# A change to a kernel

A Trainium2 kernel in raw Bass. Each change is traced through the code before it is run; then its result is given, and at the end why.

## The inputs

From the reference program:

~~~python
kernel_name = 'mk_decoder_postln_d1_seqx_r8_e80d7c'
~~~

The reference program's inputs, by name, type and shape:

~~~text
x: float32 [8, 256, 128]
ctx_1024: float32 [8, 256, 128]
L0_attn_ln_scale: float32 [128]
L0_attn_ln_bias: float32 [128]
L0_attn_qkv_kernel: float32 [128, 3, 1024]
L0_attn_out_kernel: float32 [1024, 128]
L0_xattn_Wq: float32 [128, 128]
L0_xattn_Wk: float32 [128, 128]
L0_xattn_Wv: float32 [128, 128]
L0_xattn_gru_wih: float32 [384, 128]
L0_xattn_gru_whh: float32 [384, 128]
L0_xattn_gru_bih: float32 [384]
L0_xattn_gru_bhh: float32 [384]
L0_xattn_slot_norm_w: float32 [128]
L0_xattn_input_norm_w: float32 [128]
L0_ffn_w_g: float32 [128, 8]
L0_ffn_c_fc: float32 [8, 128, 512]
L0_ffn_c_proj: float32 [8, 512, 128]
~~~

## The kernel

This version passes the check below. Parts that the changes do not touch are left out, as marked.

~~~python
from contextlib import ExitStack
import concourse.bass as bass
from concourse import mybir
F32 = mybir.dt.float32
BF16 = mybir.dt.bfloat16
I32 = mybir.dt.int32
U32 = mybir.dt.uint32
ALU = mybir.AluOpType
ACT = mybir.ActivationFunctionType
AX = mybir.AxisListType
P = 128
B8 = 8
S, B, D = 8, 256, 128
N = S * B
T = N // P
H, DH = 16, 64
HP = H // 2
SG = 4
GL = T // SG
QB = 32
ITERS = 3
E, TOPK, F = 8, 2, 512
CAP = int(TOPK * 1.25 * N / E)
CAP += CAP % 2
CT = CAP // P
NT = E * CT
FC = F // P
NOWHERE = 1 << 20
OFF = -1.0e30
NEG_INF = -1.0e9
LN_EPS, RMS_EPS, SUM_EPS, OUT_EPS = 1e-6, 1e-6, 1e-6, 1e-5
def build(nc, x, ctx_in, ln_scale, ln_bias, qkv_w, out_w, Wq, Wk, Wv, wih, whh, bih, bhh,
          slot_w, input_w, w_g, c_fc, c_proj, out):
    with ExitStack() as ctx:
        def sb(name, shape, dt=F32):
            return ctx.enter_context(nc.sbuf_tensor(name, shape, dt))
        def sem(name):
            return ctx.enter_context(nc.semaphore(name))
        ps = ctx.enter_context(nc.psum_tensor("ps", [P, 8, 512], F32))
        xg = sb("xg", [P, T, D])
        ctx_t = sb("ctx_t", [P, T, D])
        wqkv = sb("wqkv", [P, 3 * H * DH])
        wo = sb("wo", [P, HP, D])
        x1T = sb("x1T", [P, N])
        x1n = sb("x1n", [P, T, D])
        h = wqkv[:, 0:N].rearrange("p (t d) -> p t d", t=T)
        kq = sb("kq", [P, N])
        vp = sb("vp", [P, T, D])
        ident = sb("ident", [P, P])
        full_mask = sb("full_mask", [P, P])
        mask = sb("mask", [P, QB])
        ones_b = sb("ones_b", [P, P], BF16)
        not_before = sb("not_before", [P, P], BF16)
        zeros = sb("zeros", [P, 8 * D])
        lnv = sb("lnv", [P, 8])
        st = sb("st", [P, T, 6])
        mv = sb("mv", [P, T, 2])
        var = sb("var", [P, T])
        rs = sb("rs", [P, T])
        rt = sb("rt", [P, T])
        xn = sb("xn", [P, GL, D])
        lnT = sb("lnT", [P, GL * P])
        pool_a = sb("pool_a", [P, HP * 512])
        pool_k = sb("pool_k", [P, HP * GL * 2 * P])
        pool_v = sb("pool_v", [P, GL * H * DH])
        pool_p = sb("pool_p", [P, 2 * H * P])
        qT = pool_a[:, :].rearrange("p (h n) -> p h n", h=HP)
        kz = pool_k[:, :].rearrange("p (h g z n) -> p h g z n", h=HP, g=GL, z=2)
        v = pool_v[:, :].rearrange("p (g n) -> p g n", g=GL)
        pbd = pool_p[:, :].rearrange("p (r h n) -> p r h n", r=2, h=H)
# ... lines 71 to 99 left out
        at = [0]
        def carve(pool, n):
            at[0] += n
            assert at[0] <= pool.shape[1], at[0]
            return pool[:, at[0] - n:at[0]]
        e_m = carve(pool_k, 1024).rearrange("p (r m k) -> p r m k", r=2, m=2)
        vr = carve(pool_k, 4 * (D + 1)).rearrange("p (r m d) -> p r m d", r=2, m=2)
        upd = carve(pool_k, 512).rearrange("p (r t d) -> p r t d", r=2, t=2)
        updT = carve(pool_k, 512).rearrange("p (r n) -> p r n", r=2)
        trz = carve(pool_k, 1024).rearrange("p (r t d) -> p r t d", r=2, t=2)
        new = carve(pool_k, 512).rearrange("p (r t d) -> p r t d", r=2, t=2)
        sn = carve(pool_k, 512).rearrange("p (r t d) -> p r t d", r=2, t=2)
        tmp = carve(pool_k, 256).rearrange("p (t d) -> p t d", t=2)
        tmp2 = carve(pool_k, 256).rearrange("p (t d) -> p t d", t=2)
        sq_out = carve(pool_k, 8 * D)
        n_mx = sb("n_mx", [P, 2, 2])
        den = sb("den", [P, 2, 2])
        r_sum = sb("r_sum", [P, 2])
        x2 = pool_v[:, 0:T * D].rearrange("p (t c) -> p t c", t=T)
        QN = TOPK * T
        hot_lo = pool_p[:, 0:QN * P // 2].bitcast(BF16).rearrange("p (q l) -> p q l", l=P)
        rows_hi = pool_a[:, 0:QN * NT].bitcast(BF16).rearrange("p (q l) -> p q l", l=2 * NT)
        wts_hi = pool_a[:, QN * NT:QN * NT * 5 // 2].bitcast(BF16).rearrange("p (q l) -> p q l", l=3 * NT)
        at[0] = 0
        xe = carve(pool_k, 2 * CAP).rearrange("p (r j c) -> p r j c", r=2, j=CT)
        xeT = carve(pool_k, 2 * CAP).rearrange("p (r n) -> p r n", r=2)
        hT = carve(pool_k, 2 * FC * CAP).rearrange("p (r f n) -> p r f n", r=2, f=FC)
        eo = pool_a[:, 0:2 * CAP].rearrange("p (r j d) -> p r j d", r=2, j=CT)
        tile_hot = pool_v[:, T * D:T * D + QN * NT // 2].bitcast(BF16).rearrange("p (q l) -> p q l", l=NT)
        part = [xg, ctx_t]
        row_i = sb("row_i", [P, TOPK * T + 1], I32)
        row_f = sb("row_f", [P, TOPK * T + 1])
        iota_pi = sb("iota_pi", [P, P], I32)
        iota_p = sb("iota_p", [P, P])
        slot_hi = sb("slot_hi", [P, TOPK * T], I32)
        slot_lo = sb("slot_lo", [P, TOPK * T], I32)
        hi_f = sb("hi_f", [P, TOPK * T])
        lo_f = sb("lo_f", [P, TOPK * T])
        wt = sb("wt", [P, TOPK * T])
        t_row = sb("t_row", [P, NT])
        t_wt = sb("t_wt", [P, NT])
        t_tmp = sb("t_tmp", [P, NT])
        w_cut = sb("w_cut", [P, 3, TOPK * T], BF16)
        t_dst = sb("t_dst", [P, NT], I32)
        t_src = sb("t_src", [P, NT], I32)
        iota_i = sb("iota_i", [P, E], I32)
        iota_e = sb("iota_e", [P, E])
# ... lines 147 to 162 left out
        x2_rows = nc.dram_tensor("x2_rows", [N, D], F32, kind="Internal").ap()
        results = nc.dram_tensor("results", [TOPK * N, D], F32, kind="Internal").ap()
# ... lines 165 to 180 left out
        cT_full, cT_free, kq_full, kq_free, v_full, v_free = (sem(n) for n in ("cT_full", "cT_free", "kq_full", "kq_free", "v_full", "v_free"))
        x1_ready, x1T_full, x1T_free, h0_full, h0_free, x1n_ready = (sem(n) for n in (
            "x1_ready", "x1T_full", "x1T_free", "h0_full", "h0_free", "x1n_ready"))
        (sn_ready, t12_full, snh_ready, sB_full, negmax, exB, vr_ready, u_full, upd_ready, t3_full, updT_ready,
         g_full, rz_ready, npre_ready, new_ready, h_ready) = (sem(n) for n in (
             "sn_ready", "t12_full", "snh_ready", "sB_full", "negmax", "exB", "vr_ready", "u_full", "upd_ready",
             "t3_full", "updT_ready", "g_full", "rz_ready", "npre_ready", "new_ready", "h_ready"))
        r_zeroed, x2_stored, rows_a, rows_b, wts_ready, rows_full, wts_full, wts_kept, dst_ready, src_ready = (sem(n) for n in (
            "r_zeroed", "x2_stored", "rows_a", "rows_b", "wts_ready", "rows_full", "wts_full", "wts_kept", "dst_ready", "src_ready"))
        sum_ready, x2_scale, x2_low, x2_high, lg_kept = (sem(n) for n in ("sum_ready", "x2_scale", "x2_low", "x2_high", "lg_kept"))
        halves_added, y_sums = sem("halves_added"), sem("y_sums")
        lo_ready, hi_ready = sem("lo_ready"), sem("hi_ready")
        x2T_full, x2T_free, lg_full = (sem(n) for n in ("x2T_full", "x2T_free", "lg_full"))
        hot_ready, rank_full, top_ready, expt_ready = (sem(n) for n in (
            "hot_ready", "rank_full", "top_ready", "expt_ready"))
        ld_xe0, ld_xe1, ld_we0, ld_we1 = (sem(n) for n in ("ld_xe0", "ld_xe1", "ld_we0", "ld_we1"))
        ld_xe, ld_we = [ld_xe0, ld_xe1], [ld_we0, ld_we1]
        xeT_full, xeT_free, fc_full, gelu_done, pr_full, eo_ready, returned0, returned1 = (sem(n) for n in (
            "xeT_full", "xeT_free", "fc_full", "gelu_done", "pr_full", "eo_ready", "returned0", "returned1"))
        returned = [returned0, returned1]
        ld_part = [sem(f"ld_part{q}") for q in range(4)]
        y_ready, y_act = sem("y_ready"), sem("y_act")
        stored = sem("stored")
        block = ctx.enter_context(nc.Block())
        B0_ITEMS = 1 + HP + GL
        B1_ITEMS = HP + GL
        def b0_item(sg, k):
            return B0_ITEMS * sg + k
        def b1_item(sg, k):
            return B1_ITEMS * sg + k
        def wait(eng, s, value):
            if not (isinstance(value, int) and value <= 0):
                eng.wait_ge(s, value)
        def quarter(tiles, j):
            return tiles[:, 8 * (j % 2) + j // 2:8 * (j % 2) + j // 2 + 7:2, :]
        BLOCKS = ITERS * B8
        @block.sync
        def _(sp):
            def load_tokens(g0, g1, loaded):
                for g in range(g0, g1):
                    sp.dma_start(xg[:, g, :], x[:, g * 16:(g + 1) * 16, :].rearrange("s l c -> l s c")
                                 ).then_inc(loaded, 16)
            load_tokens(0, GL, ld_x)
            sp.dma_start(wqkv[:, :], qkv_w.rearrange("c t k -> c (t k)")).then_inc(ld_w, 16)
            load_tokens(GL, T, ld_x_rest)
            sp.dma_start(wo[:, :, :], out_w.rearrange("(h k) c -> k h c", k=P)).then_inc(ld_wo, 16)
            sp.dma_start(ctx_t[:, :, :], ctx_in.rearrange("s (t p) c -> p (s t) c", p=P)).then_inc(ld_ctx, 16)
            for k, w in enumerate((Wq, Wk, Wv)):
                sp.dma_start(w_nat[:, k, :], w).then_inc(ld_small, 16)
            sp.dma_start(w_nat[:, 3:6, :], wih.rearrange("(g p) c -> p g c", p=P)).then_inc(ld_small, 16)
            sp.dma_start(w_nat[:, 6:9, :], whh.rearrange("(g p) c -> p g c", p=P)).then_inc(ld_small, 16)
            for k in range(3):
                sp.dma_start(b_rows[k:k + 1, 0, :], bih.rearrange("(a n) -> a n", a=1)).then_inc(ld_bias, 16)
                sp.dma_start(b_rows[k:k + 1, 1, :], bhh.rearrange("(a n) -> a n", a=1)).then_inc(ld_bias, 16)
            sp.dma_start(wg[:, :], w_g).then_inc(ld_bias, 16)
            sp.wait_ge(zeroed, 4)
            for a in range(TOPK * N // (P * 8)):
                sp.dma_start(results[a * P * 8:(a + 1) * P * 8, :].rearrange("(p j) c -> p j c", j=8),
                             zeros[:, :].rearrange("p (j c) -> p j c", j=8)).then_inc(r_zeroed, 16)
            def load_weights(e, r, reuse):
                if reuse:
                    sp.wait_ge(pr_full, e - 1)
                sp.dma_start(cfc[:, r, :], c_fc[e]).then_inc(ld_we[r], 16)
                sp.dma_start(cpr[:, r, :, :], c_proj[e].rearrange("(f p) d -> p f d", p=P)).then_inc(ld_we[r], 16)
            load_weights(0, 0, False)
            load_weights(1, 1, False)
            for half in range(2):
                sp.wait_ge(x2_high if half else x2_low, 2)
                sp.dma_start(x2_rows[half * N // 2:(half + 1) * N // 2, :].rearrange("(t p) c -> p t c", p=P),
                             x2[:, half * T // 2:(half + 1) * T // 2, :]).then_inc(x2_stored, 16)
            for e in range(2, E):
                load_weights(e, e % 2, True)
            for r in range(2):
                sp.wait_ge(returned[r], 16 * NT // 2)
            for q in range(4):
                for k in range(TOPK):
                    sp.dma_start(part[k][:, 4 * q:4 * q + 4, :],
                                 results[k * N + q * 512:k * N + (q + 1) * 512, :].rearrange("(t p) c -> p t c", p=P)
                                 ).then_inc(ld_part[q], 16)
            out_t = out.rearrange("s (t p) c -> p (s t) c", p=P)
            for q in range(4):
                sp.wait_ge(y_act if q < 2 else y_ready, q % 2 + 1)
                sp.dma_start(out_t[:, 4 * q:4 * q + 4, :], h[:, 4 * q:4 * q + 4, :]).then_inc(stored, 16)
            sp.wait_ge(stored, 64)
        @block.gpsimd
        def _(pool):
            pool.memset(ident[:, :], 0.0).then_inc(consts, 1)
            pool.memset(full_mask[:, :], 0.0).then_inc(consts, 1)
            pool.wait_ge(consts, 2)
            pool.affine_select(out=ident[:, :], in_=ident[:, :], compare_op=ALU.not_equal, fill=1.0,
                               base=0, pattern=[[-1, P]], channel_multiplier=1).then_inc(consts, 1)
            pool.affine_select(out=full_mask[:, :], in_=full_mask[:, :], compare_op=ALU.is_ge, fill=OFF,
# ... lines 273 to 292 left out
            def link(count, ins):
                ins.then_inc(pool_link, 1)
                pool.wait_ge(pool_link, count)
# ... lines 296 to 300 left out
            pool.wait_ge(consts, 15)
            link(5, pool.tensor_scalar(b_part[:, :], b_cut[:, :], ident[0:3, 0:1], None, ALU.mult))
            for k in (1, 2):
                link(4 * k + 2, pool.tensor_tensor(b_sum[:, :], b_sum[:, :], b_cut[:, :], ALU.subtract))
                link(4 * k + 3, pool.tensor_copy(b_cut[:, :], b_sum[:, :]))
                link(4 * k + 4, pool.tensor_scalar(b_one[:, :], b_cut[:, :], ident[0:3, k:k + 1], None, ALU.mult))
                link(4 * k + 5, pool.tensor_tensor(b_part[:, :], b_part[:, :], b_one[:, :], ALU.add))
            pool.tensor_copy(bias[0:3, :], b_part[:, :]).then_inc(biases, 1)
# ... lines 309 to 313 left out
            for j in range(4):
                pool.wait_ge(h0_free, j + 1)
                pool.tensor_copy(quarter(x1n, j), quarter(h, j)).then_inc(x1n_ready, 1)
            def second_sum(b):
                pool.wait_ge(h_ready, BLOCKS - B8 + b + (2 if b < 2 else 1))
                hb = h[:, 2 * b:2 * b + 2, :]
                pool.tensor_tensor(hb, hb, x1n[:, 2 * b:2 * b + 2, :], ALU.add).then_inc(sum_ready, 1)
            for b in range(5):
                second_sum(b)
            pool.wait_ge(x2_scale, 1)
            for t in range(T // 2):
                last = pool.tensor_scalar(x2[:, t, :], h[:, t, :], mv[:, t, 0:1], rs[:, t:t + 1], ALU.subtract, ALU.mult)
                if t % 4 == 3:
                    last.then_inc(x2_low, 1)
                if t == 1:
                    second_sum(5)
                if t == 5:
                    second_sum(6)
            pool.wait_ge(hi_ready, 1)
            pool.tensor_tensor(rows_hi[:, :, 0:NT], tile_hot, row_f[:, 0:QN].unsqueeze(2).to_broadcast([P, QN, NT]),
                               ALU.mult).then_inc(rows_a, 1)
            def fetch(e, r):
                if e >= 2:
                    pool.wait_ge(xeT_full, e - 1)
                for j in range(CT):
                    c = e * CT + j
                    pool.indirect_dma_start(xe[:, r, j, :], None, x2_rows[:, :],
                                            bass.IndirectOffsetOnAxis(t_src[:, c:c + 1], 0),
                                            bounds_check=N - 1, oob_is_err=False).then_inc(ld_xe[r], 16)
            def send_back(e, r):
                pool.wait_ge(eo_ready, e + 1)
                for j in range(CT):
                    c = e * CT + j
                    pool.indirect_dma_start(results[:, :], bass.IndirectOffsetOnAxis(t_dst[:, c:c + 1], 0),
                                            eo[:, r, j, :], None, bounds_check=TOPK * N - 1, oob_is_err=False
                                            ).then_inc(returned[r], 16)
            pool.wait_ge(x2_stored, 32)
            pool.wait_ge(src_ready, 1)
            fetch(0, 0)
            fetch(1, 1)
            pool.wait_ge(r_zeroed, 16 * TOPK * N // (P * 8))
            pool.wait_ge(dst_ready, 1)
            for e in range(E):
                if e + 2 < E:
                    fetch(e + 2, e % 2)
                send_back(e, e % 2)
            for q in range(4):
                pool.wait_ge(ld_part[q], 32)
                pool.tensor_tensor(xg[:, 4 * q:4 * q + 4, :], xg[:, 4 * q:4 * q + 4, :], ctx_t[:, 4 * q:4 * q + 4, :], ALU.add
                                   ).then_inc(halves_added, 1)
        @block.tensor
        def _(pe):
            def turn_tokens(sg):
                pe.wait_ge(xn_ready, sg + 1)
                wait(pe, b0_free, b0_item(sg, 0))
                for g in range(GL):
                    last = pe.transpose(ps[:, 0, g * P:(g + 1) * P], xn[:, g, :], ident[:, :])
                last.then_inc(b0_full, 1)
            def project(sg):
                for hp in range(HP):
                    pe.wait_ge(b0_free, b0_item(sg, 1 + hp))
                    pe.matmul(ps[:, 0, :], wqkv[:, hp * P:(hp + 1) * P], lnT[:, :], start=True, stop=True
                              ).then_inc(b0_full, 1)
                    wait(pe, b1_free_dve, b1_item(sg, hp))
                    wait(pe, b1_free_act, HP * sg + hp)
                    pe.matmul(ps[:, 1, :], wqkv[:, (HP + hp) * P:(HP + hp + 1) * P], lnT[:, :],
                              start=True, stop=True).then_inc(b1_full, 1)
            def values(sg):
                for g in range(GL):
                    pe.wait_ge(b0_free, b0_item(sg, 1 + HP + g))
                    pe.matmul(ps[:, 0, :], lnT[:, g * P:(g + 1) * P], wqkv[:, 2 * H * DH:2 * H * DH + 512],
                              start=True, stop=True).then_inc(b0_full, 1)
                    pe.wait_ge(b1_free_dve, b1_item(sg, HP + g))
                    if g == 0:
                        pe.wait_ge(b1_free_act, HP * sg + HP)
                    pe.matmul(ps[:, 1, :], lnT[:, g * P:(g + 1) * P], wqkv[:, 2 * H * DH + 512:3 * H * DH],
                              start=True, stop=True).then_inc(b1_full, 1)
            def scores(sg, first, g):
# ... lines 392 to 396 left out
                for half in range(2):
                    if not (first and g == 0):
                        pe.wait_ge(s_free1 if half else s_free0, n)
                    for k in range(4):
# ... lines 401 to 405 left out
            def weigh(sg, g, first):
# ... lines 407 to 410 left out
                for half in range(2):
                    if not (first and g == 0):
                        pe.wait_ge(ctx1 if half else ctx0, n)
                        if half == 1:
# ... lines 415 to 421 left out
            def output(n):
                pe.wait_ge(ld_wo, 16)
                pe.wait_ge(ctx0, n + 1)
                pe.wait_ge(ctx1, n + 1)
                for hp in range(HP):
                    last = pe.matmul(ps[:, 7, 0:P], ctxT[:, hp, :], wo[:, hp, :], start=(hp == 0), stop=(hp == HP - 1))
                last.then_inc(o_full, 1)
            def supergroup(sg, first, final):
                project(sg)
                if not first:
                    weigh(sg - 1, 2, False)
                scores(sg, first, 0)
                if not first:
                    output(GL * sg - 2)
                    weigh(sg - 1, 3, False)
                scores(sg, first, 1)
                if not first:
                    output(GL * sg - 1)
                values(sg)
                weigh(sg, 0, first)
                scores(sg, first, 2)
                if final:
                    turn_weights()
                else:
# ... lines 446 to 450 left out
            def turn_weights():
                pe.wait_ge(ld_small, 16 * 5)
                pe.wait_ge(b0_free, b0_item(SG, 0))
                pe.matmul(ps[:, 0, 0:P], w_nat[:, 1, :], w_nat[:, 0, :], start=True, stop=True)
                for k in range(2, 5):
                    last = pe.transpose(ps[:, 0, (k - 1) * P:k * P], w_nat[:, k, :], ident[:, :])
                last.then_inc(turned_w, 1)
                pe.wait_ge(b1_free_dve, b1_item(SG, 0))
                for k in range(5, 9):
                    last = pe.transpose(ps[:, 1, (k - 5) * P:(k - 4) * P], w_nat[:, k, :], ident[:, :])
                last.then_inc(turned_w, 1)
            def turn_context(q):
                pe.wait_ge(c_scaled, q + 1)
                if q < 2:
                    pe.wait_ge(w_done_dve, 3)
                    pe.wait_ge(w_done_act, 3)
                else:
                    pe.wait_ge(cT_free, q - 1)
                for k in range(4):
                    last = pe.transpose(ps[:, q % 2, k * P:(k + 1) * P], ctx_t[:, 4 * q + k, :], ident[:, :])
                last.then_inc(cT_full, 1)
            def turn_x1(q):
                pe.wait_ge(x1_ready, q + 1)
                if q < 2:
                    pe.wait_ge(cT_free, q + 3)
                else:
                    pe.wait_ge(x1T_free, q - 1)
                for k in range(4):
                    last = pe.transpose(ps[:, q % 2, k * P:(k + 1) * P], xg[:, 4 * q + k, :], ident[:, :])
                last.then_inc(x1T_full, 1)
# ... lines 481 to 512 left out
            for j in range(4):
# ... lines 514 to 520 left out
                for k in range(4):
                    t = 2 * (4 * (j % 2) + k) + j // 2
                    last = pe.transpose(ps[:, 4 + j, k * P:(k + 1) * P], x1T[:, t * P:(t + 1) * P], ident[:, :])
                last.then_inc(h0_full, 1)
            def turn_slots(n, b):
                pe.wait_ge(sn_ready, n + 1)
                wait(pe, snh_ready, n)
                for t in range(2):
                    pe.transpose(ps[:, 0, t * P:(t + 1) * P], sn[:, b % 2, t, :], ident[:, :])
                for t in range(2):
                    last = pe.transpose(ps[:, 0, (2 + t) * P:(3 + t) * P], h[:, 2 * b + t, :], ident[:, :])
                last.then_inc(t12_full, 1)
            def score_slots(n, b):
                pe.wait_ge(snh_ready, n + 1)
                wait(pe, exB, n)
                for m in range(2):
                    last = pe.matmul(ps[:, 1, m * 256:(m + 1) * 256], kq[:, (2 * b + m) * P:(2 * b + m + 1) * P],
                                     snh[:, b % 4, 0:256], start=True, stop=True)
                last.then_inc(sB_full, 1)
            def update_slots(n, b):
                pe.wait_ge(vr_ready, n + 1)
                pe.wait_ge(exB, n + 1)
                wait(pe, upd_ready, n)
                for t in range(2):
                    for m in range(2):
                        last = pe.matmul(ps[:, 2, t * 256:t * 256 + D + 1], e_m[:, b % 2, m, t * P:(t + 1) * P],
                                         vr[:, b % 2, m, :], start=(m == 0), stop=(m == 1))
                last.then_inc(u_full, 1)
            def turn_updates(n, b):
                pe.wait_ge(upd_ready, n + 1)
                wait(pe, updT_ready, n)
                for t in range(2):
                    last = pe.transpose(ps[:, 3, t * P:(t + 1) * P], upd[:, b % 2, t, :], ident[:, :])
                last.then_inc(t3_full, 1)
            def gates(n, b):
                pe.wait_ge(updT_ready, n + 1)
                wait(pe, npre_ready, n - 1)
                for t in range(2):
                    bank = ps[:, 4 + 2 * (b % 2) + t, :]
                    pe.matmul(bank, ones_b[:, :], bias[:, :], start=True, stop=False)
                    pe.matmul(bank[:, 0:3 * D], updT[:, b % 2, t * P:(t + 1) * P], w_ih[:, :], start=False, stop=False)
                    last = pe.matmul(bank[:, D:4 * D], snh[:, b % 4, 256 + t * P:256 + (t + 1) * P], w_hh[:, :],
                                     start=False, stop=True)
                last.then_inc(g_full, 1)
            def step(n, k):
                if 0 <= k < BLOCKS:
                    turn_updates(n, k % 8)
                if 0 <= k + 3 < BLOCKS:
                    turn_slots(n + 3, (k + 3) % 8)
                if 0 <= k + 2 < BLOCKS:
                    score_slots(n + 2, (k + 2) % 8)
                if 0 <= k + 1 < BLOCKS:
                    update_slots(n + 1, (k + 1) % 8)
                if 0 <= k < BLOCKS:
                    gates(n, k % 8)
            pe.wait_ge(biases, 1)
            pe.wait_ge(h0_free, 4)
            for k in range(-3, 3):
                step(k, k)
            with pe.Fori(0, ITERS - 1) as it:
                for k in range(3, 11):
                    step(8 * it + k, k)
            for k in range(8 * (ITERS - 1) + 3, BLOCKS):
                step(k, k)
            def turn_x2(q):
                pe.wait_ge(x2_high if q >= 2 else x2_low, q % 2 + 1)
                for k in range(4):
                    last = pe.transpose(ps[:, q, k * P:(k + 1) * P], x2[:, 4 * q + k, :], ident[:, :])
                last.then_inc(x2T_full, 1)
            def logits(t0, t1, bank):
                pe.wait_ge(x2T_free, t1 // 4)
                for t in range(t0, t1):
                    last = pe.matmul(ps[:, bank, t * E:(t + 1) * E], x1T[:, t * P:(t + 1) * P], wg[:, :],
                                     start=True, stop=True)
                last.then_inc(lg_full, 1)
# ... lines 596 to 605 left out
            pe.matmul(ps[:, 7, 0:256], not_before[:, :], hot_flat, start=True, stop=True).then_inc(rank_full, 1)
            pe.wait_ge(rows_a, 1)
            pe.wait_ge(rows_b, 1)
            for k in range(TOPK):
                pe.wait_ge(lo_ready, k + 1)
                for q in range(k * T, (k + 1) * T):
                    last = pe.matmul(ps[:, 4, 0:2 * NT], hot_lo[:, q, :], rows_hi[:, q, :], start=(q == 0),
                                     stop=(q == QN - 1))
            last.then_inc(rows_full, 1)
            def weights_table():
                pe.wait_ge(wts_ready, 1)
                for q in range(QN):
                    last = pe.matmul(ps[:, 6, 0:3 * NT], hot_lo[:, q, :], wts_hi[:, q, :], start=(q == 0),
                                     stop=(q == QN - 1))
                last.then_inc(wts_full, 1)
            def turn_expert(pair, r, e):
                pe.wait_ge(ld_xe[r], 16 * CT * pair + 16 * CT)
                wait(pe, xeT_free, e)
                if isinstance(e, int) and e == 0:
                    pe.wait_ge(x2T_free, 4)
                for j in range(CT):
                    bank, col = divmod(j * P, 512)
                    last = pe.transpose(ps[:, bank, col:col + P], xe[:, r, j, :], ident[:, :])
                last.then_inc(xeT_full, 1)
            def expand_expert(pair, r, e):
                pe.wait_ge(ld_we[r], 32 * pair + 32)
                pe.wait_ge(xeT_free, e + 1)
                for f in range(FC):
                    wait(pe, gelu_done, FC * e + f - 1)
                    b0 = 2 + 2 * (f % 2)
                    w = cfc[:, r, f * P:(f + 1) * P]
                    pe.matmul(ps[:, b0, :], w, xeT[:, r, 0:512], start=True, stop=True)
                    pe.matmul(ps[:, b0 + 1, 0:CAP - 512], w, xeT[:, r, 512:CAP], start=True, stop=True
                              ).then_inc(fc_full, 1)
            def reduce_expert(e, r):
                pe.wait_ge(gelu_done, FC * e + FC)
                wait(pe, eo_ready, e)
                if isinstance(e, int) and e == 0:
                    pe.wait_ge(wts_kept, 1)
                for j in range(CT):
                    bank, col = divmod(j * P, 512)
                    for f in range(FC):
                        last = pe.matmul(ps[:, 6 + bank, col:col + P], hT[:, r, f, j * P:(j + 1) * P], cpr[:, r, f, :],
                                         start=(f == 0), stop=(f == FC - 1))
                last.then_inc(pr_full, 1)
            def experts(pair, final):
                for r in range(2):
                    e = 2 * pair + r
                    expand_expert(pair, r, e)
                    if isinstance(e, int) and e == 0:
                        weights_table()
                    if not (final and r == 1):
                        turn_expert(pair + r, 1 - r, e + 1)
                    reduce_expert(e, r)
            turn_expert(0, 0, 0)
            experts(0, False)
            with pe.Fori(1, E // 2 - 1) as pair:
                experts(pair, False)
            experts(E // 2 - 1, True)
        @block.vector
        def _(dve):
            links = [0]
            def link(ins, base=None):
                links[0] += 1
                ins.then_inc(dve_link, 1)
                dve.wait_ge(dve_link, links[0] if base is None else base + links[0])
            def rsqrt(base, a, y, t, guess=True, steps=3):
                if guess:
                    link(dve.tensor_scalar(t.bitcast(I32), a.bitcast(I32), 1, None, ALU.logical_shift_right), base)
                    link(dve.tensor_scalar(y.bitcast(I32), t.bitcast(I32), -1.0, float(0x5F3759DF), ALU.mult, ALU.add),
                         base)
                for _ in range(steps):
                    link(dve.tensor_tensor(t, y, y, ALU.mult), base)
                    link(dve.scalar_tensor_tensor(t, t, -0.5, a, ALU.mult, ALU.mult), base)
                    link(dve.scalar_tensor_tensor(y, t, 1.5, y, ALU.add, ALU.mult), base)
            def stats(g0, g1, src, eps):
                if src is not None:
                    for g in range(g0, g1):
                        last = dve.bn_stats(st[:, g, :], src[:, g, :])
                    link(last)
                if eps is None:
                    return
                for g in range(g0, g1):
                    last = dve.bn_aggr(mv[:, g, :], st[:, g, :])
                link(last)
                link(dve.tensor_scalar(var[:, g0:g1], mv[:, g0:g1, 1], eps, None, ALU.add))
                rsqrt(None, var[:, g0:g1], rs[:, g0:g1], rt[:, g0:g1])
            def normalise_in(sg):
                wait(dve, b0_full, b0_item(sg - 1, 1))
                for g in range(GL):
                    n = GL * sg + g
                    last = dve.tensor_scalar(xn[:, g, :], xg[:, n, :], mv[:, n, 0:1],
                                             rs[:, n:n + 1] if isinstance(n, int) else rs[:, bass.ds(n, 1)],
                                             ALU.subtract, ALU.mult)
                last.then_inc(xn_ready, 1)
            def key_low(sg, hp):
                dve.wait_ge(b1_full, b1_item(sg, hp) + 1)
                dve.tensor_copy(kz[0:DH, hp, :, 0, :], ps[0:DH, 1, :].rearrange("p (g n) -> p g n", g=GL)
                                ).then_inc(b1_free_dve, 1)
            def value_high(sg, g):
                dve.wait_ge(b1_full, b1_item(sg, HP + g) + 1)
                dve.tensor_copy(v[:, g, 512:1024], ps[:, 1, :]).then_inc(b1_free_dve, 1)
            def diagonal(n, g, base):
                dve.wait_ge(s_full0, n + 1)
                src = ps[:, 2:4, :].rearrange("p b (h k) -> p (b h) k", h=4)
                for q in range(4):
                    r = slice(QB * q, QB * q + QB)
                    last = dve.tensor_tensor(sc[r, g % 2, 0:8, :], src[r, :, QB * q:QB * q + QB],
                                             mask[r, :].unsqueeze(1).to_broadcast([QB, 8, QB]), ALU.add)
                last.then_inc(s_free0, 1)
            def mask_high(n, g, base):
                dve.wait_ge(s_free1, n + 1)
                hi = sc[:, g % 2, 8:16, :]
                link(dve.tensor_tensor(hi, hi, mask[:, :].unsqueeze(1).to_broadcast([P, 8, QB]), ALU.add), base)
            def shift(n, g, base):
                link(dve.tensor_reduce(mx[:, :], sc[:, g % 2, :, :], AX.X, ALU.max), base)
                dve.tensor_tensor(sc[:, g % 2, :, :], sc[:, g % 2, :, :],
                                  mx[:, :].unsqueeze(2).to_broadcast([P, H, QB]), ALU.subtract).then_inc(shifted, 1)
            def divide(n, g, base):
                dve.wait_ge(exped, n + 1)
                link(dve.tensor_reduce(sm[:, :], pc[:, g % 2, :, :], AX.X, ALU.add), base)
                link(dve.reciprocal(sm[:, :], sm[:, :]), base)
                link(dve.tensor_tensor(pc[:, g % 2, :, :], pc[:, g % 2, :, :],
                                       sm[:, :].unsqueeze(2).to_broadcast([P, H, QB]), ALU.mult), base)
            def turn_blocks(n, g, reuse):
                if reuse:
                    dve.wait_ge(spread, n - 1)
                dve.transpose(pt[:, g % 2, :, :].rearrange("p h k -> p (h k)"),
                              pc[:, g % 2, :, :].rearrange("p h k -> p (h k)")).then_inc(probs, 1)
            def context_high(n):
                dve.wait_ge(pv1, n + 1)
                dve.tensor_copy(ctxT[:, 4:8, :], ps[:, 7, :].rearrange("p (h n) -> p h n", h=4)).then_inc(ctx1, 1)
            def residual(n):
                dve.wait_ge(o_full, n + 1)
                row = xg[:, n, :]
                dve.tensor_tensor(row, row, ps[:, 7, 0:P], ALU.add).then_inc(o_free, 1)
                dve.wait_ge(o_free, n + 1)
                return dve.bn_stats(st[:, n, :], row)
            def context_scale(part):
# ... lines 745 to 752 left out
                else:
                    rsqrt(None, c_var[:, :], c_r[:, :], c_rt[:, :], False, 2)
                    dve.tensor_copy(c_rt[:, :], c_r[:, :]).then_inc(c_rs, 1)
            def supergroup(sg, first, final, base):
                for hp in range(HP):
                    key_low(sg, hp)
                    if first and hp < 6:
                        if hp == 0:
                            dve.wait_ge(ld_x_rest, 16 * (T - GL))
# ... lines 762 to 837 left out
            PER = 5 * GL
# ... lines 839 to 848 left out
            def first_norm(g0, g1):
                stats(g0, g1, None, OUT_EPS)
                for g in range(g0, g1):
                    last = dve.tensor_scalar(xg[:, g, :], xg[:, g, :], mv[:, g, 0:1], rs[:, g:g + 1],
                                             ALU.subtract, ALU.mult)
                    if g % 4 == 3:
                        last.then_inc(x1_ready, 1)
# ... lines 856 to 864 left out
            def squares(t, i):
                return dve.tensor_tensor_reduce(sq_out[:, i * D:i * D + D], h[:, t, :], h[:, t, :], 1.0, 0.0,
                                                ALU.mult, ALU.add, sq[:, t:t + 1])
            def slot_scale(t0, t1, base):
                link(dve.tensor_scalar(var[:, t0:t1], sq[:, t0:t1], 1.0 / D, RMS_EPS, ALU.mult, ALU.add), base)
                rsqrt(base, var[:, t0:t1], r_h[:, t0:t1], rt[:, t0:t1])
            def normalise_slots(n, b):
                wait(dve, t12_full, n - 1)
                dve.tensor_tensor(sn[:, b % 2, :, :], h[:, 2 * b:2 * b + 2, :],
                                  r_h[:, 2 * b:2 * b + 2].unsqueeze(2).to_broadcast([P, 2, D]), ALU.mult
                                  ).then_inc(sn_ready, 1)
            def maxima(n, b):
                dve.wait_ge(sB_full, n + 1)
                wait(dve, exB, n - 1)
                dve.tensor_reduce(n_mx[:, b % 2, :], ps[:, 1, :].rearrange("p (m k) -> p m k", m=2), AX.X, ALU.max,
                                  negate=True).then_inc(negmax, 1)
            def scale_values(n, b, base):
                dve.wait_ge(exB, n + 1)
                wait(dve, u_full, n - 1)
                link(dve.reciprocal(vr[:, b % 2, :, D:D + 1], den[:, b % 2, :].unsqueeze(2)), base)
                dve.tensor_tensor(vr[:, b % 2, :, 0:D], vp[:, 2 * b:2 * b + 2, :],
                                  vr[:, b % 2, :, D:D + 1].to_broadcast([P, 2, D]), ALU.mult).then_inc(vr_ready, 1)
            def scale_updates(n, b, base):
                dve.wait_ge(u_full, n + 1)
                wait(dve, t3_full, n - 1)
                u = ps[:, 2, :].rearrange("p (t d) -> p t d", t=2)
                link(dve.tensor_scalar(r_sum[:, :], u[:, :, D], SUM_EPS, None, ALU.add), base)
                link(dve.reciprocal(r_sum[:, :], r_sum[:, :]), base)
                dve.tensor_tensor(upd[:, b % 2, :, :], u[:, :, 0:D], r_sum[:, :].unsqueeze(2).to_broadcast([P, 2, D]),
                                  ALU.mult).then_inc(upd_ready, 1)
            def candidate(n, b, base):
                dve.wait_ge(rz_ready, n + 1)
                g = ps[:, 4 + 2 * (b % 2):6 + 2 * (b % 2), :]
                link(dve.scalar_tensor_tensor(tmp, trz[:, b % 2, :, 0:D], 1.0, g[:, :, 3 * D:4 * D], ALU.add, ALU.mult), base)
                dve.scalar_tensor_tensor(new[:, b % 2, :, :], tmp, 0.5, g[:, :, 0:D], ALU.mult, ALU.add
                                         ).then_inc(npre_ready, 1)
            def blend(n, b, base, final):
                dve.wait_ge(new_ready, n + 1)
                hb = h[:, 2 * b:2 * b + 2, :]
                nb = new[:, b % 2, :, :]
                link(dve.tensor_tensor(tmp2, hb, nb, ALU.subtract), base)
                link(dve.scalar_tensor_tensor(tmp2, trz[:, b % 2, :, D:2 * D], 1.0, tmp2, ALU.add, ALU.mult), base)
                dve.scalar_tensor_tensor(hb, tmp2, 0.5, nb, ALU.mult, ALU.add).then_inc(h_ready, 1)
                if not final:
                    dve.wait_ge(h_ready, n + 1)
                    squares(2 * b, 0)
                    link(squares(2 * b + 1, 1), base)
# ... lines 912 to 931 left out
            def tiles_stats(t0, t1):
                for t in range(t0, t1):
                    last = dve.bn_stats(st[:, t, :], h[:, t, :])
                link(last)
            def second_norm(t0, t1):
                for t in range(t0, t1):
                    last = dve.tensor_scalar(x2[:, t, :], h[:, t, :], mv[:, t, 0:1], rs[:, t:t + 1],
                                             ALU.subtract, ALU.mult)
                last.then_inc(x2_high, 1)
# ... lines 941 to 968 left out
            PER_IT = 8 * (2 + 2 + 1 + 1 + 1) + 2 * 12
# ... lines 970 to 980 left out
            second_norm(12, 16)
            def top_two(t0, t1, bank, count):
                dve.wait_ge(lg_full, count)
                link(dve.tensor_copy(lg[:, t0:t1, :], ps[:, bank, t0 * E:t1 * E].rearrange("p (t e) -> p t e", e=E)))
                for t in range(t0, t1):
                    last = dve.max(v8[:, t, :], lg[:, t, :])
                link(last)
                for t in range(t0, t1):
                    last = dve.max_index(i8[:, t, :], v8[:, t, :], lg[:, t, :])
                link(last)
# ... lines 991 to 1014 left out
            dve.tensor_tensor(tile_hot, hi_f[:, :].unsqueeze(2).to_broadcast([P, QN, NT]),
                              iota_p[:, 0:NT].unsqueeze(1).to_broadcast([P, QN, NT]), ALU.is_equal).then_inc(hi_ready, 1)
            dve.wait_ge(hi_ready, 1)
            dve.tensor_scalar(rows_hi[:, :, NT:2 * NT], tile_hot, row_f[:, QN:QN + 1], None, ALU.mult).then_inc(rows_b, 1)
            for k in range(TOPK):
                half = slice(k * T, (k + 1) * T)
# ... lines 1021 to 1043 left out
            def keep_weights():
                dve.wait_ge(wts_full, 1)
                dve.tensor_reduce(t_wt[:, :], ps[:, 6, 0:3 * NT].rearrange("p (g n) -> p n g", g=3), AX.X, ALU.add
                                  ).then_inc(wts_kept, 1)
                dve.wait_ge(wts_kept, 1)
            def take_batch(e, r):
                dve.wait_ge(xeT_full, e + 1)
                src = ps[:, 0:2, :].rearrange("p b n -> p (b n)")[:, 0:CAP]
                dve.tensor_copy(xeT[:, r, :], src).then_inc(xeT_free, 1)
            def weigh_output(pair, e, r, reuse):
                dve.wait_ge(pr_full, e + 1)
                if reuse:
                    dve.wait_ge(returned[r], 16 * CT * pair)
                src = ps[:, 6:8, :].rearrange("p b n -> p (b n)")[:, 0:CAP].rearrange("p (j d) -> p j d", j=CT)
                w = t_wt[:, e * CT:(e + 1) * CT] if isinstance(e, int) else t_wt[:, bass.ds(e * CT, CT)]
                dve.tensor_tensor(eo[:, r, :, :], src, w.unsqueeze(2).to_broadcast([P, CT, D]), ALU.mult
                                  ).then_inc(eo_ready, 1)
            def experts(pair, reuse, final):
                for r in range(2):
                    e = 2 * pair + r
                    if not (final and r == 1):
                        take_batch(e + 1, 1 - r)
                    weigh_output(pair, e, r, reuse)
# ... lines 1067 to 1087 left out
        def _(act):
            def turned(sg):
                act.wait_ge(b0_full, b0_item(sg, 0) + 1)
                act.activation(lnT[:, :], ps[:, 0, :], ACT.Identity, bias=lnv[:, 1:2], scale=lnv[:, 0:1]
                               ).then_inc(b0_free, 1)
            def query(sg, hp):
                act.wait_ge(b0_full, b0_item(sg, 1 + hp) + 1)
                act.activation(qT[:, hp, :], ps[:, 0, :], ACT.Copy).then_inc(b0_free, 1)
            def key_high(sg, hp):
                act.wait_ge(b1_full, b1_item(sg, hp) + 1)
                act.activation(kz[DH:P, hp, :, 1, :], ps[DH:P, 1, :].rearrange("p (g n) -> p g n", g=GL), ACT.Copy
                               ).then_inc(b1_free_act, 1)
            def value_low(sg, g):
                act.wait_ge(b0_full, b0_item(sg, 1 + HP + g) + 1)
                act.activation(v[:, g, 0:512], ps[:, 0, :], ACT.Copy).then_inc(b0_free, 1)
            def diagonal(n, g, reuse):
                act.wait_ge(s_full1, n + 1)
                if reuse:
                    act.wait_ge(shifted, n - 1)
                src = ps[:, 4:6, :].rearrange("p b (h k) -> p (b h) k", h=4)
                for q in range(4):
                    r = slice(QB * q, QB * q + QB)
                    last = act.activation(sc[r, g % 2, 8:16, :], src[r, :, QB * q:QB * q + QB], ACT.Copy)
                last.then_inc(s_free1, 1)
            def exponent(n, g, reuse):
                act.wait_ge(shifted, n + 1)
                if reuse:
                    act.wait_ge(probs, n - 1)
                act.activation(pc[:, g % 2, :, :], sc[:, g % 2, :, :], ACT.Exp, scale=float(DH) ** -0.5
                               ).then_inc(exped, 1)
            def expand(n, g, reuse, quadrants=range(4)):
                act.wait_ge(probs, n + 1)
                if reuse:
                    act.wait_ge(pv1, n - 1)
                for q in quadrants:
                    r = slice(QB * q, QB * q + QB)
                    last = act.activation(pbd[r, g % 2, :, QB * q:QB * q + QB], pt[r, g % 2, :, :], ACT.Copy)
                if 3 in quadrants:
                    last.then_inc(spread, 1)
            def context_low(n):
                act.wait_ge(pv0, n + 1)
                act.activation(ctxT[:, 0:4, :], ps[:, 6, :].rearrange("p (h n) -> p h n", h=4), ACT.Copy
                               ).then_inc(ctx0, 1)
            def supergroup(sg, first, final):
                for hp in range(HP):
                    query(sg, hp)
# ... lines 1134 to 1178 left out
            def keep_context(q):
                act.wait_ge(cT_full, q + 1)
                act.activation(cT[:, 512 * q:512 * q + 512], ps[:, q % 2, :], ACT.Copy).then_inc(cT_free, 1)
# ... lines 1182 to 1207 left out
            def keep_turned(n, b):
                act.wait_ge(t12_full, n + 1)
                act.activation(snh[:, b % 4, :], ps[:, 0, :], ACT.Copy).then_inc(snh_ready, 1)
            def exponents(n, b):
                act.wait_ge(negmax, n + 1)
                wait(act, u_full, n - 1)
                wait(act, vr_ready, n - 1)
                for m in range(2):
                    last = act.activation(e_m[:, b % 2, m, :], ps[:, 1, m * 256:(m + 1) * 256], ACT.Exp,
                                          bias=n_mx[:, b % 2, m:m + 1], accum_out=den[:, b % 2, m:m + 1])
                last.then_inc(exB, 1)
            def keep_updates(n, b):
                act.wait_ge(t3_full, n + 1)
                act.activation(updT[:, b % 2, :], ps[:, 3, 0:256], ACT.Copy).then_inc(updT_ready, 1)
            def half_tanh(n, b):
                act.wait_ge(g_full, n + 1)
                wait(act, h_ready, n - 1)
                act.activation(trz[:, b % 2, :, :], ps[:, 4 + 2 * (b % 2):6 + 2 * (b % 2), D:3 * D], ACT.Tanh, scale=0.5
                               ).then_inc(rz_ready, 1)
            def new_tanh(n, b):
                act.wait_ge(npre_ready, n + 1)
                act.activation(new[:, b % 2, :, :], new[:, b % 2, :, :], ACT.Tanh).then_inc(new_ready, 1)
            def step(n, k):
                if 0 <= k < BLOCKS:
                    keep_updates(n, k % 8)
                if 0 <= k - 1:
                    half_tanh(n - 1, (k - 1) % 8)
                if 0 <= k + 3 < BLOCKS:
                    keep_turned(n + 3, (k + 3) % 8)
                if 0 <= k - 1:
                    new_tanh(n - 1, (k - 1) % 8)
                if 0 <= k + 2 < BLOCKS:
                    exponents(n + 2, (k + 2) % 8)
# ... lines 1241 to 1252 left out
            act.activation(lnv[:, 5:6], lnv[:, 0:1], ACT.Gelu)
            def gelu(pair, r, e):
                for f in range(FC):
                    act.wait_ge(fc_full, FC * e + f + 1)
                    wait(act, pr_full, e - 1)
                    b0 = 2 + 2 * (f % 2)
                    src = ps[:, b0:b0 + 2, :].rearrange("p b n -> p (b n)")[:, 0:CAP]
                    act.activation(hT[:, r, f, :], src, ACT.Gelu).then_inc(gelu_done, 1)
            def experts(pair):
                for r in range(2):
                    gelu(pair, r, 2 * pair + r)
# ... lines 1264 to 1271 left out
_INS = ['x', 'ctx_1024', 'L0_attn_ln_scale', 'L0_attn_ln_bias', 'L0_attn_qkv_kernel', 'L0_attn_out_kernel',
# ... lines 1273 to 1275 left out
def kernel(**inputs):
# ... lines 1277 to 1281 left out
    for name in _INS:
        a = np.ascontiguousarray(inputs[name])
        arrays[f"in_{name}"] = a
        args.append(nc.dram_tensor(f"in_{name}", a.shape, mybir.dt.from_np(a.dtype), kind="ExternalInput").ap())
    args.append(nc.dram_tensor("out", (S, B, D), F32, kind="ExternalOutput").ap())
# ... lines 1287 to 1290 left out
~~~

## The check

Each version is built for the chip and then run in the instruction-level simulator with its race detector on. The run must end, and the outputs must be finite and agree with the reference within bounds. A version can fail by a data race, a semaphore race, a deadlock, NaN or inf, wrong values, a read of memory that it has not written, or a refusal by the build. The simulator fills memory that was never written with NaN and refuses most reads of bytes that still belong to an earlier tile.

## Change 1, to the kernel above

~~~diff
--- before.py
+++ after.py
@@ -42,10 +42,11 @@
         wqkv = sb("wqkv", [P, 3 * H * DH])
         wo = sb("wo", [P, HP, D])
         x1T = sb("x1T", [P, N])
-        x1n = sb("x1n", [P, T, D])
         h = wqkv[:, 0:N].rearrange("p (t d) -> p t d", t=T)
-        kq = sb("kq", [P, N])
-        vp = sb("vp", [P, T, D])
+        pool_x = sb("pool_x", [P, 3 * T * D])
+        kq = pool_x[:, 0:N]
+        vp = pool_x[:, N:2 * N].rearrange("p (t d) -> p t d", t=T)
+        x1n = pool_x[:, 2 * N:3 * N].rearrange("p (t d) -> p t d", t=T)
         ident = sb("ident", [P, P])
         full_mask = sb("full_mask", [P, P])
         mask = sb("mask", [P, QB])
@@ -121,7 +122,7 @@
         rows_hi = pool_a[:, 0:QN * NT].bitcast(BF16).rearrange("p (q l) -> p q l", l=2 * NT)
         wts_hi = pool_a[:, QN * NT:QN * NT * 5 // 2].bitcast(BF16).rearrange("p (q l) -> p q l", l=3 * NT)
         at[0] = 0
-        xe = carve(pool_k, 2 * CAP).rearrange("p (r j c) -> p r j c", r=2, j=CT)
+        xe = pool_x[:, 0:NT * D].rearrange("p (j c) -> p j c", j=NT)
         xeT = carve(pool_k, 2 * CAP).rearrange("p (r n) -> p r n", r=2)
         hT = carve(pool_k, 2 * FC * CAP).rearrange("p (r f n) -> p r f n", r=2, f=FC)
         eo = pool_a[:, 0:2 * CAP].rearrange("p (r j d) -> p r j d", r=2, j=CT)
@@ -193,8 +194,8 @@
         x2T_full, x2T_free, lg_full = (sem(n) for n in ("x2T_full", "x2T_free", "lg_full"))
         hot_ready, rank_full, top_ready, expt_ready = (sem(n) for n in (
             "hot_ready", "rank_full", "top_ready", "expt_ready"))
-        ld_xe0, ld_xe1, ld_we0, ld_we1 = (sem(n) for n in ("ld_xe0", "ld_xe1", "ld_we0", "ld_we1"))
-        ld_xe, ld_we = [ld_xe0, ld_xe1], [ld_we0, ld_we1]
+        ld_xe = [sem(f"ld_xe{e}") for e in range(E)]
+        ld_we = [sem(f"ld_we{r}") for r in range(2)]
         xeT_full, xeT_free, fc_full, gelu_done, pr_full, eo_ready, returned0, returned1 = (sem(n) for n in (
             "xeT_full", "xeT_free", "fc_full", "gelu_done", "pr_full", "eo_ready", "returned0", "returned1"))
         returned = [returned0, returned1]
@@ -332,14 +333,11 @@
             pool.wait_ge(hi_ready, 1)
             pool.tensor_tensor(rows_hi[:, :, 0:NT], tile_hot, row_f[:, 0:QN].unsqueeze(2).to_broadcast([P, QN, NT]),
                                ALU.mult).then_inc(rows_a, 1)
-            def fetch(e, r):
-                if e >= 2:
-                    pool.wait_ge(xeT_full, e - 1)
-                for j in range(CT):
-                    c = e * CT + j
-                    pool.indirect_dma_start(xe[:, r, j, :], None, x2_rows[:, :],
+            def fetch(e):
+                for c in range(e * CT, (e + 1) * CT):
+                    pool.indirect_dma_start(xe[:, c, :], None, x2_rows[:, :],
                                             bass.IndirectOffsetOnAxis(t_src[:, c:c + 1], 0),
-                                            bounds_check=N - 1, oob_is_err=False).then_inc(ld_xe[r], 16)
+                                            bounds_check=N - 1, oob_is_err=False).then_inc(ld_xe[e], 16)
             def send_back(e, r):
                 pool.wait_ge(eo_ready, e + 1)
                 for j in range(CT):
@@ -349,14 +347,15 @@
                                             ).then_inc(returned[r], 16)
             pool.wait_ge(x2_stored, 32)
             pool.wait_ge(src_ready, 1)
-            fetch(0, 0)
-            fetch(1, 1)
+            AHEAD = 4
+            for e in range(AHEAD):
+                fetch(e)
             pool.wait_ge(r_zeroed, 16 * TOPK * N // (P * 8))
             pool.wait_ge(dst_ready, 1)
             for e in range(E):
-                if e + 2 < E:
-                    fetch(e + 2, e % 2)
                 send_back(e, e % 2)
+                if e + AHEAD < E:
+                    fetch(e + AHEAD)
             for q in range(4):
                 pool.wait_ge(ld_part[q], 32)
                 pool.tensor_tensor(xg[:, 4 * q:4 * q + 4, :], xg[:, 4 * q:4 * q + 4, :], ctx_t[:, 4 * q:4 * q + 4, :], ALU.add
@@ -618,17 +617,18 @@
                     last = pe.matmul(ps[:, 6, 0:3 * NT], hot_lo[:, q, :], wts_hi[:, q, :], start=(q == 0),
                                      stop=(q == QN - 1))
                 last.then_inc(wts_full, 1)
-            def turn_expert(pair, r, e):
-                pe.wait_ge(ld_xe[r], 16 * CT * pair + 16 * CT)
+            def turn_expert(e):
+                pe.wait_ge(ld_xe[e], 16 * CT)
                 wait(pe, xeT_free, e)
-                if isinstance(e, int) and e == 0:
+                if e == 0:
                     pe.wait_ge(x2T_free, 4)
                 for j in range(CT):
                     bank, col = divmod(j * P, 512)
-                    last = pe.transpose(ps[:, bank, col:col + P], xe[:, r, j, :], ident[:, :])
+                    last = pe.transpose(ps[:, bank, col:col + P], xe[:, e * CT + j, :], ident[:, :])
                 last.then_inc(xeT_full, 1)
-            def expand_expert(pair, r, e):
-                pe.wait_ge(ld_we[r], 32 * pair + 32)
+            def expand_expert(e):
+                r = e % 2
+                pe.wait_ge(ld_we[r], 32 * (e // 2 + 1))
                 pe.wait_ge(xeT_free, e + 1)
                 for f in range(FC):
                     wait(pe, gelu_done, FC * e + f - 1)
@@ -637,10 +637,11 @@
                     pe.matmul(ps[:, b0, :], w, xeT[:, r, 0:512], start=True, stop=True)
                     pe.matmul(ps[:, b0 + 1, 0:CAP - 512], w, xeT[:, r, 512:CAP], start=True, stop=True
                               ).then_inc(fc_full, 1)
-            def reduce_expert(e, r):
+            def reduce_expert(e):
+                r = e % 2
                 pe.wait_ge(gelu_done, FC * e + FC)
                 wait(pe, eo_ready, e)
-                if isinstance(e, int) and e == 0:
+                if e == 0:
                     pe.wait_ge(wts_kept, 1)
                 for j in range(CT):
                     bank, col = divmod(j * P, 512)
@@ -648,20 +649,14 @@
                         last = pe.matmul(ps[:, 6 + bank, col:col + P], hT[:, r, f, j * P:(j + 1) * P], cpr[:, r, f, :],
                                          start=(f == 0), stop=(f == FC - 1))
                 last.then_inc(pr_full, 1)
-            def experts(pair, final):
-                for r in range(2):
-                    e = 2 * pair + r
-                    expand_expert(pair, r, e)
-                    if isinstance(e, int) and e == 0:
-                        weights_table()
-                    if not (final and r == 1):
-                        turn_expert(pair + r, 1 - r, e + 1)
-                    reduce_expert(e, r)
-            turn_expert(0, 0, 0)
-            experts(0, False)
-            with pe.Fori(1, E // 2 - 1) as pair:
-                experts(pair, False)
-            experts(E // 2 - 1, True)
+            turn_expert(0)
+            for e in range(E):
+                expand_expert(e)
+                if e == 0:
+                    weights_table()
+                if e + 1 < E:
+                    turn_expert(e + 1)
+                reduce_expert(e)
         @block.vector
         def _(dve):
             links = [0]
~~~

### Trace

1. The hunks in order.
- `x1n`, `kq` and `vp` become views of a new `pool_x` of 3·T·D columns.
- `xe` leaves `pool_k` and becomes NT tiles of `pool_x`; `xeT` and `hT` slide down in `pool_k`.
- `ld_xe` becomes eight semaphores; `ld_we` keeps two.
- Pool: `fetch(e)` loses its `xeT_full` wait and writes `xe[:, c, :]`.
- Pool: four fetches go ahead (`AHEAD = 4`), and `send_back` now precedes the next fetch.
- PE: `turn_expert`, `expand_expert` and `reduce_expert` take a plain `e`, and the `Fori` over pairs is unrolled.

2. Sizes. CAP = int(2·1.25·2048/8) = 640, CT = 5, NT = 40, FC = 4, QN = 32. `pool_x` has 6144 fp32 columns, 24 KiB per partition, equal to the three tensors removed. `kq` is 0..2047, `vp` 2048..4095, `x1n` 4096..6143. `xe` takes 40·128 = 5120 columns, 0..5119, inside the pool. Expert e owns 640e..640e+639: experts 0 to 2 lie in `kq`, 3 straddles `kq` and `vp`, 4 and 5 lie in `vp`, 6 straddles `vp` and `x1n`, 7 lies in `x1n`. Of `x1n`, tiles 0..7 are overwritten and 8..15 are not. Space does not grow.

3. Operand forms. `kq[:, (2 * b + m) * P:...]`, `vp[:, 2 * b:2 * b + 2, :]` and `quarter(x1n, j)` now index access patterns instead of tensors. `h` was already such a view and goes through `quarter` too. The partition dimension stays dim 0 with one row step, and every inner run is contiguous. Legal.

4. Can a fetch overwrite `kq` while PE still reads it? The last reader is `score_slots` for block n = 23. It increments `sB_full`; `maxima` waits on that and increments `negmax`; `exponents` gives `exB`; then `update_slots`, `gates` and `blend` lead to `h_ready`. The fetches stand behind `pool.wait_ge(x2_stored, 32)`. The two SP stores each add 16, after `x2_low` reaches 2 and `x2_high` reaches 2. `x2_high` comes from DVE's `second_norm`, whose last call, `second_norm(12, 16)`, reads `h` tiles 14 and 15, the result of block 7's last blend. Two of two stores are needed, so every `kq` read lies before fetch(0).

5. `vp` is read by `scale_values` on DVE, which increments `vr_ready`; PE's `update_slots` waits for `vr_ready` n+1 before the chain of step 4 continues. The same `x2_stored` wait therefore covers it.

6. `x1n` tiles 0..7 are read by Pool in `second_sum(b)` for b = 0..3. Pool instructions do not fence the Q7 cores, so is a DMA issued later from Pool safe? Each sum increments `sum_ready`; the normalisation follows `x2_scale`, and `x2_low` depends on it. The wait on `sum_ready` is in a left-out part of the DVE code. There is independent room, though: fetch(6), the first to touch `x1n`, follows send_back(2), which waits `eo_ready` ≥ 3; and the Pool `tensor_scalar` instructions on these `h` tiles feed `x2_low`, then the stores. Each core works its own partitions in program order, so completion of those instructions on all cores implies the earlier sums are through. The printed `second_sum` calls for b = 4, 5, 6 read tiles 8..13, outside `xe`.

7. Bytes read before written. Indirect fetches use `oob_is_err=False`, so a row with an index past N-1 leaves its destination untouched and PE then transposes old bytes. Are those old bytes ever NaN? `score_slots` reads `kq` tiles 0..15 and `update_slots` needs `vp` tiles 0..15, so both are filled. The four `quarter` copies cover all 16 `x1n` tiles: j=0 gives 0,2,4,6; j=1 gives 8,10,12,14; j=2 and j=3 give the odd ones. Everything left behind is finite. `hot_lo` matmuls leave zero weight where no token selects a slot, and `t_dst` is what keeps the row out of `results`. Stale content cannot turn into a used value through a new path.

8. `pool_k`. With `at[0] = 0`, `xeT` is 0..1279 and `hT` 1280..6399 of 8192. The first lies over `e_m` (0..1023) and part of `vr`; the second over the rest of `vr`, `upd`, `updT`, `trz`, `new`, `sn`, `tmp`, `tmp2`, `sq_out` (5124..6147). `take_batch(0)` writes `xeT` after `xeT_full` 1, which PE raises after its last read of `e_m`; the TensorE page of the Trainium skill says matmuls start and complete in program order. ACT writes `hT` only after `fc_full`, which follows `xeT_free` from DVE, long after the last `blend`. Any carve in lines left out would start at 6400, past all of these. No live overlap.

9. Reuse of `xe`. The removed `pool.wait_ge(xeT_full, e - 1)` protected a two-slot buffer. Now expert 4 writes 2560..3199 and expert 0 owns 0..639; no two experts share a column, so no reader has to be waited for.

10. Completion of fetches. Five DMAs each add 16 to `ld_xe[e]`, total 80, and PE waits `16 * CT` = 80. The DMA page of the Trainium skill says only the full count proves that the data landed, and that a semaphore shared by DMAs in flight can mislead at intermediate values; here the wait is for the total of its only five. `ld_we[r]` needs 32·(e//2+1): e=0 gives 32, e=5 gives 96, e=7 gives 128, two DMAs per load. Six more semaphores join about 73 printed ones; the lines left out hold some more, below the 256 on the core, of which some are reserved, on any plausible reading.

11. Does the new Pool order make a cycle? Experts 0..3 are fetched before any wait on `eo_ready`. send_back(0) needs `eo_ready` 1, thus reduce(0), which on PE follows turn_expert(1), already fetched. fetch(4) follows. send_back(1) needs turn_expert(2); send_back(2) needs turn_expert(3). send_back(3) needs turn_expert(4), fetched after send_back(0). For send_back(6), turn_expert(7) needs fetch(7), issued after send_back(3). No turn waits for a send that comes after it. DVE's `weigh_output` for e=2 waits `returned[0]` ≥ 80, posted by send_back(0), which Pool has issued without needing `eo_ready` 3. The chain drains through e=7, where no turn remains.

12. PE unrolling. e=0: `wait(pe, xeT_free, 0)` is skipped and `x2T_free` 4 is taken; `gelu_done` −1 and 0 are skipped. e=3: expand waits `xeT_free` 4, `gelu_done` 11 for f=0; reduce waits `gelu_done` 16 and `eo_ready` 3. e=7: turn is skipped, expand waits `xeT_free` 8, reduce waits `gelu_done` 32. These equal the values the loop formed. DVE's and ACT's counts per expert are untouched: one `xeT_full`, four `fc_full`, one `pr_full`. Slot `r = e % 2` of `xeT`, `hT`, `cfc`, `cpr` agrees with `take_batch(e + 1, 1 - r)` and `gelu`.

13. `send_back` versus zeroing: both `r_zeroed` and `dst_ready` still stand before the loop, and fetches write only SBUF. The 20 fetches queued early are 2560 row descriptors per side, small against the ring carveout.

14. Weighing. No step found a fault. The riskiest new access is the fetch into `kq` and `vp`, closed by `pool.wait_ge(x2_stored, 32)`; next is fetch(6) into `x1n`, closed by the same wait plus distance. The residue is unseen lines that might read `kq`, `vp` or `x1n` tiles 0..7 late. The forecast is that the version passes.

Verdict before the run: it passes the check (chance of passing: 89 in 100).

### Result

The version passed the check.

## Why change 1 passed

A near version failed with a semaphore race:

~~~text
SemaphoreRace: PE (I-2009) waits for semaphore $193 ld_xe0 >= 80, which can be met by Pool (I-233) (incremented it to 16), Pool (I-236) (incremented it to 32), Pool (I-239) (incremented it to 48), Pool (I-242) (incremented it to 64), Pool (I-245) (incremented it to 80) and also by Pool (I-263) (incremented it to 96), Pool (I-266) (incremented it to 112), Pool (I-269) (incremented it to 128), Pool (I-272) (incremented it to 144), Pool (I-275) (incremented it to 160): on hardware the wait may pass after either.
~~~

From that version to this one:

~~~diff
--- before.py
+++ after.py
@@ -195,6 +195,6 @@
         hot_ready, rank_full, top_ready, expt_ready = (sem(n) for n in (
             "hot_ready", "rank_full", "top_ready", "expt_ready"))
-        ld_xe0, ld_xe1, ld_we0, ld_we1 = (sem(n) for n in ("ld_xe0", "ld_xe1", "ld_we0", "ld_we1"))
-        ld_xe, ld_we = [ld_xe0, ld_xe1], [ld_we0, ld_we1]
+        ld_xe = [sem(f"ld_xe{e}") for e in range(E)]
+        ld_we = [sem(f"ld_we{r}") for r in range(2)]
         xeT_full, xeT_free, fc_full, gelu_done, pr_full, eo_ready, returned0, returned1 = (sem(n) for n in (
             "xeT_full", "xeT_free", "fc_full", "gelu_done", "pr_full", "eo_ready", "returned0", "returned1"))
@@ -338,5 +338,5 @@
                     pool.indirect_dma_start(xe[:, c, :], None, x2_rows[:, :],
                                             bass.IndirectOffsetOnAxis(t_src[:, c:c + 1], 0),
-                                            bounds_check=N - 1, oob_is_err=False).then_inc(ld_xe[e % 2], 16)
+                                            bounds_check=N - 1, oob_is_err=False).then_inc(ld_xe[e], 16)
             def send_back(e, r):
                 pool.wait_ge(eo_ready, e + 1)
@@ -619,5 +619,5 @@
                 last.then_inc(wts_full, 1)
             def turn_expert(e):
-                pe.wait_ge(ld_xe[e % 2], 16 * CT * (e // 2 + 1))
+                pe.wait_ge(ld_xe[e], 16 * CT)
                 wait(pe, xeT_free, e)
                 if e == 0:
~~~

The place most exposed is the completion count of the fetches. The change removes `pool.wait_ge(xeT_full, e - 1)` and sets `AHEAD = 4`, so experts 0 and 2 are both fetched with no wait between them.

In the near version both post to `ld_xe[e % 2]`, and PE waits `16 * CT * (e // 2 + 1)`, which is 80 for expert 0. The message shows that wait on `ld_xe0` met by five Pool increments up to 80 and also by five more up to 160: two batches of CT = 5 DMAs, most likely experts 0 and 2. The rule is in the message, and the DMA page of the Trainium skill gives the ground: engines of a later DMA can fill the count before an earlier one has landed.

Here `.then_inc(ld_xe[e], 16)` gives each expert its own semaphore, and `pe.wait_ge(ld_xe[e], 16 * CT)` asks for 80, the whole of its only five DMAs. In the kernel before the change, the `xeT_full` wait held fetch(2) until PE had transposed expert 0.

The bytes are safe too: `pool.wait_ge(x2_stored, 32)` puts the fetches after the slot loop's reads of `kq` and `vp`, and no two experts share a column of `xe`.

On a chip. No chip run of this version is shown, and a pass in the simulator leaves that open.

The trace in hindsight. The forecast was right. Step 10 decided it: five DMAs, 80, one semaphore per expert. Step 4 closed the overwrite of `kq`, and step 11 the deadlock.

Step 6 holds at "fetch(6), the first to touch `x1n`, follows send_back(2)": the loop runs send_back(e) and then fetch(e + 4), so fetch(6) does follow send_back(2), but the same step's "room" is only extra; the `x2_stored` wait carries it. That order therefore stands, and so do the tile numbers.



Step 6 rested partly on a left-out wait on `sum_ready`, and step 7 on unseen lines that build `t_src` and `t_dst`. The pass settles both for the simulator, and the doubt about late readers of `x1n`.

To carry over. When a change removes the wait that spaced out DMA batches sharing a semaphore, check that each batch now in flight has its own semaphore, unless the increments that a wait does not count are still ordered after that wait or after the increments it counts, and that the wait asks for that batch's full count.
